# A change to a kernel

A Trainium2 kernel in Tile for eight cores. Each change is traced through the code before it is run; then its result is given, and at the end why.

## The inputs

From the reference program:

~~~python
kernel_name = 'mk_conv_preact_d2_conv_nchw32_r4_3a4aba'
~~~

The reference program's inputs, by name, type and shape, before any split over the cores:

~~~text
x: bfloat16 [8, 32, 128, 128]
L0_conv_weight: bfloat16 [32, 32, 3, 3]
L0_conv_bias: bfloat16 [32]
L1_conv_weight1: bfloat16 [32, 32, 36]
L1_conv_weight2: bfloat16 [32, 32, 36]
~~~

## The kernel

This version passes the check below.

~~~python
from contextlib import ExitStack
import numpy as np
from concourse import mybir
import concourse.bass as bass
from concourse.libnrt import PhysicalAddress, get_dma_mask_from_physical, logical_to_physical_core_id
A = mybir.AluOpType
AF = mybir.ActivationFunctionType
X = mybir.AxisListType.X
BF = mybir.dt.bfloat16
F32 = mybir.dt.float32
F16 = mybir.dt.float16
EPS = 1e-5
TAPS = [
    ((1, 1), [(0, 1.0)]),
    ((1, 2), [(15, 0.0317460335791111), (22, 0.9682539701461792)]),
    ((1, 0), [(18, 0.01587301678955555), (19, 0.01587301678955555), (25, 0.4841269850730896), (26, 0.4841269850730896)]),
    ((2, 1), [(16, 0.007936508394777775), (17, 0.02380952425301075), (23, 0.2420634925365448), (24, 0.726190447807312)]),
    ((0, 1), [(20, 0.02380952425301075), (21, 0.007936508394777775), (27, 0.726190447807312), (28, 0.2420634925365448)]),
]
def input_shard_spec():
    return {}
def _consts():
    k = np.arange(128)
    mg1 = (k[:, None] // 2 == k[None] // 2) / 16.0
    mg2 = ((k[:, None] % 32) // 2 == (k[None] % 32) // 2) / 64.0
    mi2 = (k[:, None] % 32 == k[None] % 32) / 32.0
    return np.concatenate([mg1, mg2, mi2], 1).astype(np.float32)
def kernel(tc, ins, outs):
    nc = tc.nc
    x, w0, b0, w1, w2 = (ins[k] for k in ("x", "L0_conv_weight", "L0_conv_bias", "L1_conv_weight1", "L1_conv_weight2"))
    o = outs[0]
    V, S, G, PE = nc.vector, nc.scalar, nc.gpsimd, nc.tensor
    ET = mybir.EngineType
    cn = nc.inline_tensor(_consts())
    with ExitStack() as es:
        sb = es.enter_context(tc.sbuf_pool(name="sb", bufs=1))
        tp = es.enter_context(tc.sbuf_pool(name="tp", bufs=2))
        t4 = es.enter_context(tc.sbuf_pool(name="t4", bufs=4))
        pc = es.enter_context(tc.tile_pool(name="pc", bufs=8, space=bass.MemoryType.PSUM))
        def T(shape, dt, name):
            return sb.tile(shape, dt, name=name)
        def bank():
            return pc.tile([128, 512], F32, name="pc")
        pid = nc.sync.partition_id()
        prev = (pid + 7) % 8
        nxt = (pid + 1) % 8
        es.enter_context(tc.manual_schedule(engines={ET.PE, ET.DVE, ET.Activation, ET.Pool, ET.SP}))
        wn0 = T([32, 32, 9], BF, "wn0")
        wn = T([64, 32, 36], BF, "wn")
        bn = T([32, 1], BF, "bn")
        cst = T([128, 384], F32, "cst")
        S.dma_start(out=wn0[:], in_=w0.rearrange("o i a b -> o i (a b)"))
        S.dma_start(out=bn[:], in_=b0.rearrange("(o u) -> o u", u=1))
        S.dma_start(out=cst[:], in_=cn[:, :])
        mg1, mg2, mi2 = (cst[:, 128 * i:128 * i + 128] for i in range(3))
        xq = [T([128, 22, 128], BF, f"xq{s}") for s in range(2)]
        xr = [T([128, 4, 8, 128], BF, f"xr{s}") for s in range(2)]
        xvs = [x[4 * s:4 * s + 4].rearrange("b c h w -> (b c) h w") for s in range(2)]
        xps = [x[4 * s:4 * s + 4].rearrange("b c h w -> c b h w") for s in range(2)]
        for s in range(2):
            nc.sync.dma_start(out=xq[s][:, 3:19, :], in_=xvs[s][:, bass.ds(pid * 16, 16), :])
        for s in range(2):
            nc.sync.dma_start(out=xq[s][:, 0:3, :], in_=xvs[s][:, bass.ds(prev * 16 + 13, 3), :])
            nc.sync.dma_start(out=xq[s][:, 19:22, :], in_=xvs[s][:, bass.ds(nxt * 16, 3), :])
            if s == 0:
                nc.sync.dma_start(out=wn[0:32], in_=w1[:, :, :])
                nc.sync.dma_start(out=wn[32:64], in_=w2[:, :, :])
        for s in range(2):
            d, xp = xr[s], xps[s]
            nc.sync.dma_start(out=d[0:32, :, 2:8, :], in_=xp[:, :, bass.ds(pid * 16, 6), :])
            nc.sync.dma_start(out=d[32:64], in_=xp[:, :, bass.ds(pid * 16 + 2, 8), :])
            nc.sync.dma_start(out=d[64:96], in_=xp[:, :, bass.ds(pid * 16 + 6, 8), :])
            nc.sync.dma_start(out=d[96:128, :, 0:6, :], in_=xp[:, :, bass.ds(pid * 16 + 10, 6), :])
            nc.sync.dma_start(out=d[0:32, :, 0:2, :], in_=xp[:, :, bass.ds(prev * 16 + 14, 2), :])
            nc.sync.dma_start(out=d[96:128, :, 6:8, :], in_=xp[:, :, bass.ds(nxt * 16, 2), :])
        epsb = T([128, 1], F32, "epsb")
        G.memset(epsb[:], EPS)
        warm = T([128, 1], F32, "warm")
        S.activation(warm[:], epsb[:], AF.Sqrt)
        ones = T([128, 128], F32, "ones")
        G.memset(ones[:], 1.0)
        ident = T([128, 128], F32, "ident")
        G.affine_select(out=ident[:], in_=ones[:], pattern=[[-1, 128]], base=0, channel_multiplier=1, compare_op=A.is_equal, fill=0.0)
        idb = T([128, 128], BF, "idb")
        G.tensor_copy(idb[:], ident[:])
        idh = T([32, 32], F16, "idh")
        G.tensor_copy(idh[:], ident[0:32, 0:32])
        sel = T([32, 4, 32], F32, "sel")
        G.tensor_copy(sel[:], ident[0:32, 0:32].unsqueeze(1).to_broadcast([32, 4, 32]))
        c1536 = T([128, 1], F32, "c1536")
        G.memset(c1536[:], 1536.0)
        zero = T([128, 64], F32, "zero")
        G.memset(zero[:], 0.0)
        Q = [T([128, 22, 130], F16, f"q{s}") for s in range(2)]
        Y = [T([128, 4, 8, 130], BF, f"y{s}") for s in range(2)]
        C1 = [T([128, 18, 130], BF, f"c1_{s}") for s in range(2)]
        RL = [T([128, 18, 130], BF, f"rl{s}") for s in range(2)]
        C2 = [T([128, 4, 512], BF, f"c2_{s}") for s in range(2)]
        for s in range(2):
            G.memset(Q[s][:, :, 0:130:129], 1536.0)
            G.memset(RL[s][:, :, 0:130:129], 0.0)
        sw1 = T([32, 1], F32, "sw1")
        V.tensor_reduce(out=sw1[:], in_=wn0[:].rearrange("p a b -> p (a b)"), axis=X, op=A.max, apply_absolute_value=True)
        dsw = T([32, 32], F32, "dsw")
        V.tensor_scalar(out=dsw[:], in0=ident[0:32, 0:32], scalar1=sw1[:], scalar2=None, op0=A.mult)
        psw = bank()
        PE.matmul(psw[:, 0:32], ones[0:32, :], dsw[:], start=True, stop=True)
        swb = T([128, 1], F32, "swb")
        V.reduce_max(out=swb[:], in_=psw[:, 0:32], axis=X)
        isw = T([128, 1], F32, "isw")
        V.reciprocal(out=isw[:], in_=swb[:])
        MAG = 12582912.0
        qf = T([32, 9, 32], F32, "qf")
        qn = T([32, 9, 32], F16, "qn")
        V.tensor_scalar(out=isw[:], in0=isw[:], scalar1=127.0, scalar2=None, op0=A.mult)
        V.tensor_scalar(out=qf[:], in0=wn0[:].rearrange("p i t -> p t i"), scalar1=isw[0:32, :], scalar2=MAG, op0=A.mult, op1=A.add)
        V.tensor_scalar(out=qf[:], in0=qf[:], scalar1=-MAG, scalar2=127.0, op0=A.add, op1=A.min)
        G.tensor_scalar(out=qn[:], in0=qf[:], scalar1=-127.0, scalar2=None, op0=A.max)
        pid_g = nc.gpsimd.partition_id()
        mtab = T([128, 2, 8], F32, "mtab")
        G.memset(mtab[:], 1.0)
        G.memset(mtab[:, 0, 0:1], 0.0)
        G.memset(mtab[:, 1, 7:8], 0.0)
        mk = T([128, 2], F32, "mk")
        G.tensor_copy(mk[:], mtab[:, :, bass.ds(pid_g, 1)].rearrange("p a u -> p (a u)"))
        cmk = T([128, 2], F32, "cmk")
        G.tensor_scalar(out=cmk[:], in0=mk[:], scalar1=-1.0, scalar2=1.0, op0=A.mult, op1=A.add)
        st1 = T([128, 2, 4], F32, "st1")
        own = [xq[s][:, 3:19, :].rearrange("p h w -> p (h w)") for s in range(2)]
        for s in range(2):
            f = [tp.tile([128, 1024], BF, name=f"fold{k}") for k in range(2)]
            ops = (A.max, A.min)
            for k in range(2):
                V.tensor_tensor(out=f[k][:], in0=own[s][:, 0:1024], in1=own[s][:, 1024:2048], op=ops[k])
            n = 512
            while n >= 128:
                for k in range(2):
                    V.tensor_tensor(out=f[k][:, 0:n], in0=f[k][:, 0:n], in1=f[k][:, n:2 * n], op=ops[k])
                n //= 2
            V.tensor_reduce(out=st1[:, s, 2:3], in_=f[0][:, 0:128], axis=X, op=A.max)
            V.tensor_reduce(out=st1[:, s, 3:4], in_=f[1][:, 0:128], axis=X, op=A.min)
        V.tensor_scalar(out=st1[:, :, 3], in0=st1[:, :, 3], scalar1=-1.0, scalar2=None, op0=A.mult)
        WL0 = T([128, 9, 32], F16, "WL0")
        WL = [T([128, 5, 32], BF, f"WLd{i}") for i in range(2)]
        def spread(dst, src, row, e, taps):
            p0 = bank()
            for t in range(taps):
                for g in range(4):
                    PE.matmul(p0[32 * g:32 * g + 32, 32 * t:32 * t + 32], src[row:row + 32, t, :], e, start=True, stop=True)
            S.activation(dst[:].rearrange("p t o -> p (t o)"), p0[:, 0:32 * taps], AF.Identity)
        for s in range(2):
            pf = bank()
            for j in range(16):
                PE.matmul(pf[:, 0:128], own[s][:, 128 * j:128 * j + 128], idb[:], start=j == 0, stop=j == 15)
            jk = tp.tile([128, 2048], BF, name="jk")
            S.activation(jk[:], own[s], AF.Square, scale=float(1.0 / np.sqrt(2048.0)), accum_out=st1[:, s, 1:2])
            fs = tp.tile([128, 128], F32, name="fs")
            S.activation(fs[:], pf[:, 0:128], AF.Identity, scale=1.0 / 2048)
            pm1 = bank()
            PE.matmul(pm1[:, 0:1], fs[:], ones[:, 0:1], start=True, stop=True)
            S.activation(st1[:, s, 0:1], pm1[:, 0:1], AF.Identity)
            if s == 0:
                spread(WL0, qn, 0, idh[:], 9)
        al1 = T([128, 8, 2, 4], F32, "al1")
        alg = [T([128, 8, 4, 2], F32, f"alg{s}") for s in range(2)]
        ali = [T([128, 8, 4, 6], F32, f"ali{s}") for s in range(2)]
        alj = [T([128, 8, 4, 2], F32, f"alj{s}") for s in range(2)]
        rb = [T([128, 8, 4, 512], BF, f"rb{s}") for s in range(2)]
        ob = [T([128, 4, 512], BF, f"ob{s}") for s in range(2)]
        bufs = [al1[:]] + [t[:] for l in (alg, ali, alj, rb) for t in l]
        cc = es.enter_context(tc.collective(replica_groups=[list(range(8))], shared_outs=bufs, sems=21))
        sem = list(cc.sems)
        def exch(al, st, k):
            cc.remote_dma_broadcast_einops(al, st, remote_sem=sem[k], repeat="R p f -> S p R f")
            cc.wait_inc(sem[k], 16, acquire=[al])
        def fl(ap):
            return ap.rearrange("p r a b -> p r (a b)")
        exch(fl(al1[:]), st1[:].rearrange("p s k -> p (s k)"), 0)
        acc = T([64, 5, 32], F32, "acc")
        kn = T([64, 5, 32], BF, "kn")
        for n in range(4):
            for t, (_, terms) in enumerate(TAPS):
                if n < len(terms):
                    k, c = terms[n]
                    dst = kn[:, t, :] if n == len(terms) - 1 else acc[:, t, :]
                    if n == 0:
                        V.tensor_scalar(out=dst, in0=wn[:, :, k], scalar1=c, scalar2=None, op0=A.mult)
                    else:
                        V.scalar_tensor_tensor(out=dst, in0=wn[:, :, k], scalar=c, in1=acc[:, t, :], op0=A.mult, op1=A.add)
        bq = T([32, 2], F32, "bq")
        V.reduce_sum(out=bq[:, 1:2], in_=qn[:].rearrange("p t i -> p (t i)"), axis=X)
        G.tensor_scalar(out=bq[:, 1:2], in0=bq[:, 1:2], scalar1=-1536.0, scalar2=None, op0=A.mult)
        G.tensor_copy(bq[:, 0:1], bn[:])
        def moments(pref, mat, al):
            n, k = al.shape[2], al.shape[3]
            pg = bank()
            PE.matmul(pg[:, 0:8 * n * k], mat, al.rearrange("p r s k -> p (r s k)"), start=True, stop=True)
            mm = T([128, n, 2], F32, pref + "mm")
            V.tensor_reduce(out=mm[:], in_=pg[:, 0:8 * n * k].rearrange("p (r s k) -> p s k r", r=8, s=n)[:, :, 0:2, :], axis=X, op=A.add)
            nv = T([128, n], F32, pref + "nv")
            V.tensor_tensor(out=nv[:], in0=mm[:, :, 0], in1=mm[:, :, 0], op=A.mult)
            V.tensor_tensor(out=nv[:], in0=mm[:, :, 1], in1=nv[:], op=A.subtract)
            sd = T([128, n], F32, pref + "sd")
            S.activation(sd[:], nv[:], AF.Sqrt, bias=epsb[:])
            return mm, sd
        def recip(pref, sd, n):
            r = T([128, n], F32, pref + "r")
            V.reciprocal(out=r[:], in_=sd[:])
            return r
        mx = T([128, 2, 2], F32, "mx")
        V.tensor_reduce(out=mx[:], in_=al1[:, :, :, 2:4].rearrange("p r s k -> p s k r"), axis=X, op=A.max)
        mm1, sd1 = moments("g1", mg1, al1[:])
        mean = mm1[:, :, 0]
        va = T([128, 2], F32, "va")
        vb = T([128, 2], F32, "vb")
        nm = T([128, 2], F32, "nm")
        V.tensor_tensor(out=va[:], in0=mx[:, :, 0], in1=mean, op=A.subtract)
        V.tensor_tensor(out=vb[:], in0=mx[:, :, 1], in1=mean, op=A.add)
        V.tensor_scalar(out=nm[:], in0=mean, scalar1=-1.0, scalar2=None, op0=A.mult)
        V.tensor_tensor(out=va[:], in0=va[:], in1=vb[:], op=A.max)
        r1 = recip("g1", sd1, 2)
        vm = T([128, 1], F32, "vm")
        V.tensor_tensor(out=va[:], in0=va[:], in1=r1[:], op=A.mult)
        V.tensor_tensor(out=vm[:], in0=va[:, 0:1], in1=va[:, 1:2], op=A.max)
        dg = T([128, 128], F32, "dg")
        V.tensor_scalar(out=dg[:], in0=ident[:], scalar1=vm[:], scalar2=None, op0=A.mult)
        pd = bank()
        PE.matmul(pd[:, 0:128], ones[:], dg[:], start=True, stop=True)
        sx = T([128, 1], F32, "sx")
        V.reduce_max(out=sx[:], in_=pd[:, 0:128], axis=X)
        isx = T([128, 1], F32, "isx")
        V.reciprocal(out=isx[:], in_=sx[:])
        qa = T([128, 2], F32, "qa")
        V.tensor_scalar(out=qa[:], in0=r1[:], scalar1=isx[:], scalar2=127.0, op0=A.mult, op1=A.mult)
        qb = T([128, 2], F32, "qb")
        for s in range(2):
            V.scalar_tensor_tensor(out=qb[:, s:s + 1], in0=nm[:, s:s + 1], scalar=qa[:, s:s + 1], in1=c1536[:], op0=A.mult, op1=A.add)
        qah = T([128, 2, 2], F32, "qah")
        qbh = T([128, 2, 2], F32, "qbh")
        for e in range(2):
            G.tensor_scalar(out=qah[:, e, :], in0=qa[:], scalar1=mk[:, e:e + 1], scalar2=None, op0=A.mult)
            G.tensor_scalar(out=qbh[:, e, :], in0=qb[:], scalar1=-1536.0, scalar2=mk[:, e:e + 1], op0=A.add, op1=A.mult)
            G.tensor_scalar(out=qbh[:, e, :], in0=qbh[:, e, :], scalar1=1536.0, scalar2=None, op0=A.add)
        pbq = bank()
        PE.matmul(pbq[:, 0:2], sel[:].rearrange("p g c -> p (g c)"), bq[:], start=True, stop=True)
        bqs = T([128, 2], F32, "bqs")
        S.activation(bqs[:], pbq[:, 0:2], AF.Identity)
        sc = T([128, 1], F32, "sc")
        G.tensor_scalar(out=sc[:], in0=sx[:], scalar1=swb[:], scalar2=1.0 / 16129.0, op0=A.mult, op1=A.mult)
        bcor = T([128, 1], F32, "bcor")
        G.tensor_scalar(out=bcor[:], in0=bqs[:, 1:2], scalar1=sc[:], scalar2=bqs[:, 0:1], op0=A.mult, op1=A.add)
        for i in range(2):
            spread(WL[i], kn, 32 * i, idb[32 * i:32 * i + 32, 32 * i:32 * i + 32], 5)
        def quant(s):
            for lo, hi, a, b in ((3, 19, qa[:, s:s + 1], qb[:, s:s + 1]), (0, 3, qah[:, 0, s:s + 1], qbh[:, 0, s:s + 1]), (19, 22, qah[:, 1, s:s + 1], qbh[:, 1, s:s + 1])):
                v = Q[s][:, lo:hi, 1:129]
                V.tensor_scalar(out=v, in0=xq[s][:, lo:hi, :], scalar1=a, scalar2=b, op0=A.mult, op1=A.add)
                V.tensor_scalar(out=v, in0=v, scalar1=1663.0, scalar2=1409.0, op0=A.min, op1=A.max)
        stg = [T([128, 4, 2], F32, f"stg{s}") for s in range(2)]
        bsg = [T([128, 4, 6], F32, f"bsg{s}") for s in range(2)]
        def ex2(st, bs):
            for i in range(4):
                V.bn_aggr(out=st[:, i, :], in_=bs[:, i, :])
            sq = tp.tile([128, 4], F32, name="sq")
            V.tensor_tensor(out=sq[:], in0=st[:, :, 0], in1=st[:, :, 0], op=A.mult)
            V.tensor_tensor(out=st[:, :, 1], in0=st[:, :, 1], in1=sq[:], op=A.add)
        def c0_mm(s, halo):
            p = [bank() for _ in range(4)]
            def taps(lo, hi):
                for t in range(lo, hi):
                    dy, dx = t // 3, t % 3
                    for i in range(4):
                        rows = slice(32 * i, 32 * i + 32)
                        for q in range(4):
                            b = 4 * q + dy
                            if halo:
                                rhs = Q[s][rows, b:b + 8, dx:dx + 128].rearrange("p (a two) w -> p a two w", two=2)[:, 0:4:3]
                            else:
                                rhs = Q[s][rows, b + 2:b + 6, dx:dx + 128]
                            PE.matmul(p[i][32 * q:32 * q + 32, :], WL0[rows, t, :], rhs, start=t == 0, stop=t == 8)
            return p, taps
        def c0_evac(p):
            cv = []
            for i in range(4):
                c = t4.tile([128, 4, 128], BF, name="cv")
                S.activation(c[:].rearrange("p a w -> p (a w)"), p[i][:], AF.Identity, bias=bcor[:], scale=sc[:])
                cv.append(c)
            return cv
        def c0_own(s, cv):
            for i in range(4):
                yo = Y[s][:, i, 2:6, 1:129]
                V.tensor_tensor(out=yo, in0=xr[s][:, i, 2:6, :], in1=cv[i][:], op=A.add)
                V.bn_stats(out=bsg[s][:, i, :], in_=yo)
            ex2(stg[s], bsg[s])
            exch(fl(alg[s][:]), stg[s][:].rearrange("p a b -> p (a b)"), 1 + s)
        def c0_halo(s, cv):
            for i in range(4):
                V.tensor_tensor(out=Y[s][:, i].rearrange("p (a two) w -> p a two w", two=2)[:, 0:4:3, :, 1:129],
                                in0=xr[s][:, i].rearrange("p (a two) w -> p a two w", two=2)[:, 0:4:3],
                                in1=cv[i][:].rearrange("p (a two) w -> p a two w", two=2), op=A.add)
            for e, row in ((0, 1), (1, 6)):
                g = slice(0, 32) if e == 0 else slice(96, 128)
                v = Y[s][g, :, row, 1:129]
                V.tensor_scalar(out=v, in0=v, scalar1=mk[g, e:e + 1], scalar2=None, op0=A.mult)
        W1s = [T([128, 4, 5, 32], BF, f"W1_{s}") for s in range(2)]
        mob = [T([128, 4, 2], BF, f"mob{s}") for s in range(2)]
        def gn2(s):
            mm, sd = moments(f"g2{s}", mg2, alg[s][:])
            G.tensor_tensor(out=Y[s][:, :, :, 0:130:129], in0=zero[:].rearrange("p (i a b) -> p i a b", i=4, b=2),
                            in1=mm[:, :, 0:1].unsqueeze(3).to_broadcast([128, 4, 8, 2]), op=A.add)
            for e in range(2):
                G.tensor_scalar(out=mob[s][:, :, e], in0=mm[:, :, 0], scalar1=cmk[:, e:e + 1], scalar2=None, op0=A.mult)
            r = recip(f"g2{s}", sd, 4)
            for i in range(4):
                if i < 2:
                    V.tensor_scalar(out=W1s[s][:, i], in0=WL[0][:], scalar1=r[:, i:i + 1], scalar2=None, op0=A.mult)
                else:
                    S.activation(W1s[s][:, i], WL[0][:], AF.Identity, scale=r[:, i:i + 1])
        def c1_own(s):
            p = [bank() for _ in range(4)]
            for t, ((dy, dx), _) in enumerate(TAPS):
                for q in range(4):
                    rows = slice(32 * q, 32 * q + 32)
                    for i in range(4):
                        last = t == 4 and q in (1, 2)
                        PE.matmul(p[q][32 * i:32 * i + 32, :], W1s[s][rows, i, t, :], Y[s][rows, i, 1 + dy:5 + dy, dx:dx + 128], start=t == 0, stop=last)
            for i in range(4):
                for q, t, e, c in ((0, 4, 0, 0), (3, 3, 1, 384)):
                    rows = slice(32 * q, 32 * q + 32)
                    PE.matmul(p[q][32 * i:32 * i + 32, c:c + 128], W1s[s][rows, i, t, :], mob[s][rows, i, e:e + 1].to_broadcast([32, 128]), start=False, stop=True)
            return p
        bsi = [T([128, 4, 6], F32, f"bsi{s}") for s in range(2)]
        def c1_post(s, p):
            for q in range(4):
                d = C1[s][:, 1 + 4 * q:5 + 4 * q, 1:129]
                S.activation(d, p[q][:].rearrange("p (a w) -> p a w", w=128), AF.Identity)
                V.bn_stats(out=bsi[s][:, q, :], in_=d)
            exch(fl(ali[s][:]), bsi[s][:].rearrange("p a b -> p (a b)"), 3 + s)
        def c1_halo(s):
            p = [bank() for _ in range(2)]
            for t, ((dy, dx), _) in enumerate(TAPS):
                for e, q, b in ((0, 0, 0), (1, 3, 5)):
                    rows = slice(32 * q, 32 * q + 32)
                    for i in range(4):
                        PE.matmul(p[e][32 * i:32 * i + 32, 0:128], W1s[s][rows, i, t, :], Y[s][rows, i, b + dy, dx:dx + 128], start=t == 0, stop=t == 4)
            for e in range(2):
                S.activation(C1[s][:, 17 * e, 1:129], p[e][:, 0:128], AF.Identity, scale=mk[:, e:e + 1])
        W2a = [T([128, 5, 32], BF, f"W2a{s}") for s in range(2)]
        W2b = [T([128, 5, 32], BF, f"W2b{s}") for s in range(2)]
        moi = [T([128, 2], BF, f"moi{s}") for s in range(2)]
        def in1(s):
            mv = T([128, 2], F32, f"imv{s}")
            V.bn_aggr(out=mv[:], in_=ali[s][:].rearrange("p r a b -> p (r a b)"))
            m = mv[:, 0:1]
            sd = T([128, 1], F32, f"isd{s}")
            S.activation(sd[:], mv[:, 1:2], AF.Sqrt, bias=epsb[:])
            G.tensor_scalar(out=C1[s][:, :, 0:130:129], in0=zero[:, 0:36].rearrange("p (a b) -> p a b", b=2), scalar1=m, scalar2=None, op0=A.add)
            G.tensor_scalar(out=moi[s][:], in0=cmk[:], scalar1=m, scalar2=None, op0=A.mult)
            nmk = T([128, 2], F32, f"nmk{s}")
            G.tensor_scalar(out=nmk[:], in0=mk[:], scalar1=m, scalar2=-1.0, op0=A.mult, op1=A.mult)
            V.tensor_scalar(out=RL[s][:, 1:17, 1:129], in0=C1[s][:, 1:17, 1:129], scalar1=m, scalar2=0.0, op0=A.subtract, op1=A.max)
            r = T([128, 1], F32, f"ir{s}")
            V.reciprocal(out=r[:], in_=sd[:])
            V.tensor_scalar(out=W2a[s][:], in0=WL[1][:], scalar1=r[:], scalar2=0.2, op0=A.mult, op1=A.mult)
            V.tensor_scalar(out=W2b[s][:], in0=WL[1][:], scalar1=r[:], scalar2=0.8, op0=A.mult, op1=A.mult)
            for e in range(2):
                V.tensor_scalar(out=RL[s][:, 17 * e, 1:129], in0=C1[s][:, 17 * e, 1:129], scalar1=nmk[:, e:e + 1], scalar2=0.0, op0=A.add, op1=A.max)
        stj = [T([128, 4, 2], F32, f"stj{s}") for s in range(2)]
        bsj = [T([128, 4, 6], F32, f"bsj{s}") for s in range(2)]
        def c2_mm(s):
            p = [bank() for _ in range(4)]
            n = 0
            for src, w in ((C1[s], W2a[s]), (RL[s], W2b[s])):
                for t, ((dy, dx), _) in enumerate(TAPS):
                    for i in range(4):
                        rows = slice(32 * i, 32 * i + 32)
                        for q in range(4):
                            PE.matmul(p[i][32 * q:32 * q + 32, :], w[rows, t, :], src[rows, 4 * q + dy:4 * q + dy + 4, dx:dx + 128], start=n == 0, stop=n == 9 and q in (1, 2))
                    n += 1
            for i in range(4):
                rows = slice(32 * i, 32 * i + 32)
                for q, t, e, c in ((0, 4, 0, 0), (3, 3, 1, 384)):
                    PE.matmul(p[i][32 * q:32 * q + 32, c:c + 128], W2a[s][rows, t, :], moi[s][rows, e:e + 1].to_broadcast([32, 128]), start=False, stop=True)
            return p
        def c2_post(s, p):
            for i in range(4):
                S.activation(C2[s][:, i, :], p[i][:], AF.Identity)
                V.bn_stats(out=bsj[s][:, i, :], in_=C2[s][:, i, :])
            ex2(stj[s], bsj[s])
            exch(fl(alj[s][:]), stj[s][:].rearrange("p a b -> p (a b)"), 5 + s)
        def in2(s):
            mm, sd = moments(f"i2{s}", mi2, alj[s][:])
            r = recip(f"i2{s}", sd, 4)
            ab = T([128, 3, 4], F32, f"jab{s}")
            V.tensor_scalar(out=ab[:, 0, :], in0=r[:], scalar1=0.8, scalar2=None, op0=A.mult)
            V.scalar_tensor_tensor(out=ab[:, 1, :], in0=mm[:, :, 0], scalar=-0.8, in1=r[:], op0=A.mult, op1=A.mult)
            V.tensor_scalar(out=ab[:, 2, :], in0=r[:], scalar1=0.2, scalar2=None, op0=A.mult)
            for i in range(4):
                rl = t4.tile([128, 512], BF, name="rl2")
                c = C2[s][:, i, :]
                c2 = t4.tile([128, 512], BF, name="c2n")
                S.activation(rl[:], c, AF.Relu, bias=ab[:, 1, i:i + 1], scale=ab[:, 0, i:i + 1])
                V.tensor_scalar(out=c2[:], in0=c, scalar1=mm[:, i, 0:1], scalar2=ab[:, 2, i:i + 1], op0=A.subtract, op1=A.mult)
                c2v = c2[:].rearrange("p (a w) -> p a w", w=128)
                V.tensor_tensor(out=c2v, in0=c2v, in1=Y[s][:, i, 2:6, 1:129], op=A.add)
                V.tensor_tensor(out=ob[s][:, i, :], in0=c2[:], in1=rl[:], op=A.add)
        def gather(s):
            ov = o[4 * s:4 * s + 4].rearrange("i c (r q a) w -> r q c i (a w)", r=8, q=4)
            def store(src, r):
                for q in range(4):
                    nc.sync.dma_start(out=ov[r, q], in_=src[32 * q:32 * q + 32])
            for arm in tc.SwitchCoreId([ET.Pool, ET.SP]):
                lg = arm.logical
                r = lg % 8
                base = lg - r
                dphys = logical_to_physical_core_id(base, arm.node_id_4, trn_type="TRN2")
                pa = PhysicalAddress.from_phys(dphys)
                mask = get_dma_mask_from_physical(arm.pa.phys, dphys)
                if r == 0:
                    store(ob[s][:], 0)
                    for q in range(1, 8):
                        sp = logical_to_physical_core_id(base + q, arm.node_id_4, trn_type="TRN2")
                        tot = bin(get_dma_mask_from_physical(sp, dphys)).count("1")
                        cc.wait_inc(sem[7 + 7 * s + q - 1], tot, acquire=[rb[s][:, q]])
                        store(rb[s][:, q], q)
                else:
                    cc.remote_dma(rb[s][:, r].rearrange("p a b -> p (a b)"), ob[s][:].rearrange("p a b -> p (a b)"), remote_sem=sem[7 + 7 * s + r - 1], pid=pa.pnc, routing_id=pa.rid, dma_engine_mask=mask)
        quant(0)
        pa_, ta = c0_mm(0, False)
        ta(0, 9)
        quant(1)
        cva = c0_evac(pa_)
        ph, th = c0_mm(0, True)
        th(0, 9)
        c0_own(0, cva)
        cvh = c0_evac(ph)
        pb_, tb = c0_mm(1, False)
        tb(0, 9)
        c0_halo(0, cvh)
        cvb = c0_evac(pb_)
        gn2(0)
        pbh, tbh = c0_mm(1, True)
        tbh(0, 5)
        pa1 = c1_own(0)
        tbh(5, 9)
        c0_own(1, cvb)
        c1_post(0, pa1)
        c1_halo(0)
        cvbh = c0_evac(pbh)
        c0_halo(1, cvbh)
        in1(0)
        pa2 = c2_mm(0)
        gn2(1)
        pb1 = c1_own(1)
        c2_post(0, pa2)
        c1_post(1, pb1)
        c1_halo(1)
        in2(0)
        in1(1)
        pb2 = c2_mm(1)
        c2_post(1, pb2)
        in2(1)
        gather(0)
        gather(1)
~~~

## The check

Each version is built for the chip and then run in the instruction-level simulator with its race detector on. The run must end, and the outputs must be finite and agree with the reference within bounds. A version can fail by a data race, a semaphore race, a deadlock, NaN or inf, wrong values, a read of memory that it has not written, or a refusal by the build. The simulator fills memory that was never written with NaN and refuses most reads of bytes that still belong to an earlier tile. Tile gives a tile its slot at its first write; tiles of one tag take their slots in the order in which the code first writes them, while other ready work may be reordered; a deadlock over slots is found when the kernel is built.

## Change 1, to the kernel above

~~~diff
--- before.py
+++ after.py
@@ -22,8 +22,8 @@
 def _consts():
     k = np.arange(128)
     mg1 = (k[:, None] // 2 == k[None] // 2) / 16.0
-    mg2 = ((k[:, None] % 32) // 2 == (k[None] % 32) // 2) / 64.0
-    mi2 = (k[:, None] % 32 == k[None] % 32) / 32.0
+    mg2 = ((k[:, None] % 32) // 2 == (k[None] % 32) // 2) / (64.0 * 512)
+    mi2 = (k[:, None] % 32 == k[None] % 32) / (32.0 * 512)
     return np.concatenate([mg1, mg2, mi2], 1).astype(np.float32)
 def kernel(tc, ins, outs):
     nc = tc.nc
@@ -45,6 +45,15 @@
         prev = (pid + 7) % 8
         nxt = (pid + 1) % 8
         es.enter_context(tc.manual_schedule(engines={ET.PE, ET.DVE, ET.Activation, ET.Pool, ET.SP}))
+        al1 = T([128, 8, 2, 4], F32, "al1")
+        alg = [T([128, 8, 4, 2], F32, f"alg{s}") for s in range(2)]
+        ali = [T([128, 8, 4, 6], F32, f"ali{s}") for s in range(2)]
+        alj = [T([128, 8, 4, 2], F32, f"alj{s}") for s in range(2)]
+        rb = [T([128, 8, 4, 512], BF, f"rb{s}") for s in range(2)]
+        ob = [T([128, 4, 512], BF, f"ob{s}") for s in range(2)]
+        bufs = [al1[:]] + [t[:] for l in (alg, ali, alj, rb) for t in l]
+        cc = es.enter_context(tc.collective(replica_groups=[list(range(8))], shared_outs=bufs, sems=35))
+        sem = list(cc.sems)
         wn0 = T([32, 32, 9], BF, "wn0")
         wn = T([64, 32, 36], BF, "wn")
         bn = T([32, 1], BF, "bn")
@@ -65,14 +74,19 @@
             if s == 0:
                 nc.sync.dma_start(out=wn[0:32], in_=w1[:, :, :])
                 nc.sync.dma_start(out=wn[32:64], in_=w2[:, :, :])
-        for s in range(2):
-            d, xp = xr[s], xps[s]
-            nc.sync.dma_start(out=d[0:32, :, 2:8, :], in_=xp[:, :, bass.ds(pid * 16, 6), :])
-            nc.sync.dma_start(out=d[32:64], in_=xp[:, :, bass.ds(pid * 16 + 2, 8), :])
-            nc.sync.dma_start(out=d[64:96], in_=xp[:, :, bass.ds(pid * 16 + 6, 8), :])
-            nc.sync.dma_start(out=d[96:128, :, 0:6, :], in_=xp[:, :, bass.ds(pid * 16 + 10, 6), :])
-            nc.sync.dma_start(out=d[0:32, :, 0:2, :], in_=xp[:, :, bass.ds(prev * 16 + 14, 2), :])
-            nc.sync.dma_start(out=d[96:128, :, 6:8, :], in_=xp[:, :, bass.ds(nxt * 16, 2), :])
+        def load_xr(after):
+            for s in range(2):
+                d, xp = xr[s], xps[s]
+                for n, (dst, src) in enumerate((
+                        (d[0:32, :, 2:8, :], xp[:, :, bass.ds(pid * 16, 6), :]),
+                        (d[32:64], xp[:, :, bass.ds(pid * 16 + 2, 8), :]),
+                        (d[64:96], xp[:, :, bass.ds(pid * 16 + 6, 8), :]),
+                        (d[96:128, :, 0:6, :], xp[:, :, bass.ds(pid * 16 + 10, 6), :]),
+                        (d[0:32, :, 0:2, :], xp[:, :, bass.ds(prev * 16 + 14, 2), :]),
+                        (d[96:128, :, 6:8, :], xp[:, :, bass.ds(nxt * 16, 2), :]))):
+                    i = nc.sync.dma_start(out=dst, in_=src)
+                    if s == 0 and n == 0:
+                        tc.add_manual_dep(i.ins, after.ins.name, mybir.DependencyInfo(mybir.DependencyClass.Sync, mybir.DependencyReason.DATA), reason="the small exchange goes ahead of these loads")
         epsb = T([128, 1], F32, "epsb")
         G.memset(epsb[:], EPS)
         warm = T([128, 1], F32, "warm")
@@ -111,11 +125,22 @@
         V.reciprocal(out=isw[:], in_=swb[:])
         MAG = 12582912.0
         qf = T([32, 9, 32], F32, "qf")
-        qn = T([32, 9, 32], F16, "qn")
+        qn = T([32, 10, 32], F16, "qn")
         V.tensor_scalar(out=isw[:], in0=isw[:], scalar1=127.0, scalar2=None, op0=A.mult)
         V.tensor_scalar(out=qf[:], in0=wn0[:].rearrange("p i t -> p t i"), scalar1=isw[0:32, :], scalar2=MAG, op0=A.mult, op1=A.add)
         V.tensor_scalar(out=qf[:], in0=qf[:], scalar1=-MAG, scalar2=127.0, op0=A.add, op1=A.min)
-        G.tensor_scalar(out=qn[:], in0=qf[:], scalar1=-127.0, scalar2=None, op0=A.max)
+        G.tensor_scalar(out=qn[:, 0:9, :], in0=qf[:], scalar1=-127.0, scalar2=None, op0=A.max)
+        qs = T([32, 32], F32, "qs")
+        V.tensor_reduce(out=qs[:], in_=qn[:, 0:9, :].rearrange("p t i -> p i t"), axis=X, op=A.add)
+        V.tensor_scalar(out=qn[:, 9, :], in0=qs[:], scalar1=-1.0, scalar2=None, op0=A.mult)
+        off = T([128, 512], F16, "off")
+        G.memset(off[:], 1536.0)
+        bnf = T([32, 1], F32, "bnf")
+        G.tensor_copy(bnf[:], bn[:])
+        pbq = bank()
+        PE.matmul(pbq[:, 0:1], sel[:].rearrange("p g c -> p (g c)"), bnf[:], start=True, stop=True)
+        bcor = T([128, 1], F32, "bcor")
+        S.activation(bcor[:], pbq[:, 0:1], AF.Identity)
         pid_g = nc.gpsimd.partition_id()
         mtab = T([128, 2, 8], F32, "mtab")
         G.memset(mtab[:], 1.0)
@@ -125,6 +150,8 @@
         G.tensor_copy(mk[:], mtab[:, :, bass.ds(pid_g, 1)].rearrange("p a u -> p (a u)"))
         cmk = T([128, 2], F32, "cmk")
         G.tensor_scalar(out=cmk[:], in0=mk[:], scalar1=-1.0, scalar2=1.0, op0=A.mult, op1=A.add)
+        cmq = T([128, 2], F32, "cmq")
+        G.tensor_scalar(out=cmq[:], in0=cmk[:], scalar1=1536.0, scalar2=None, op0=A.mult)
         st1 = T([128, 2, 4], F32, "st1")
         own = [xq[s][:, 3:19, :].rearrange("p h w -> p (h w)") for s in range(2)]
         for s in range(2):
@@ -140,8 +167,13 @@
             V.tensor_reduce(out=st1[:, s, 2:3], in_=f[0][:, 0:128], axis=X, op=A.max)
             V.tensor_reduce(out=st1[:, s, 3:4], in_=f[1][:, 0:128], axis=X, op=A.min)
         V.tensor_scalar(out=st1[:, :, 3], in0=st1[:, :, 3], scalar1=-1.0, scalar2=None, op0=A.mult)
-        WL0 = T([128, 9, 32], F16, "WL0")
+        WL0 = T([128, 10, 32], F16, "WL0")
         WL = [T([128, 5, 32], BF, f"WLd{i}") for i in range(2)]
+        junk = T([128, 512], BF, "junk")
+        G.memset(junk[:], 0.0)
+        def warmup(p, n):
+            for _ in range(n):
+                PE.matmul(p[:], junk[:, 0:128], junk[:], start=True, stop=True)
         def spread(dst, src, row, e, taps):
             p0 = bank()
             for t in range(taps):
@@ -160,16 +192,7 @@
             PE.matmul(pm1[:, 0:1], fs[:], ones[:, 0:1], start=True, stop=True)
             S.activation(st1[:, s, 0:1], pm1[:, 0:1], AF.Identity)
             if s == 0:
-                spread(WL0, qn, 0, idh[:], 9)
-        al1 = T([128, 8, 2, 4], F32, "al1")
-        alg = [T([128, 8, 4, 2], F32, f"alg{s}") for s in range(2)]
-        ali = [T([128, 8, 4, 6], F32, f"ali{s}") for s in range(2)]
-        alj = [T([128, 8, 4, 2], F32, f"alj{s}") for s in range(2)]
-        rb = [T([128, 8, 4, 512], BF, f"rb{s}") for s in range(2)]
-        ob = [T([128, 4, 512], BF, f"ob{s}") for s in range(2)]
-        bufs = [al1[:]] + [t[:] for l in (alg, ali, alj, rb) for t in l]
-        cc = es.enter_context(tc.collective(replica_groups=[list(range(8))], shared_outs=bufs, sems=21))
-        sem = list(cc.sems)
+                spread(WL0, qn, 0, idh[:], 10)
         def exch(al, st, k):
             cc.remote_dma_broadcast_einops(al, st, remote_sem=sem[k], repeat="R p f -> S p R f")
             cc.wait_inc(sem[k], 16, acquire=[al])
@@ -187,10 +210,6 @@
                         V.tensor_scalar(out=dst, in0=wn[:, :, k], scalar1=c, scalar2=None, op0=A.mult)
                     else:
                         V.scalar_tensor_tensor(out=dst, in0=wn[:, :, k], scalar=c, in1=acc[:, t, :], op0=A.mult, op1=A.add)
-        bq = T([32, 2], F32, "bq")
-        V.reduce_sum(out=bq[:, 1:2], in_=qn[:].rearrange("p t i -> p (t i)"), axis=X)
-        G.tensor_scalar(out=bq[:, 1:2], in0=bq[:, 1:2], scalar1=-1536.0, scalar2=None, op0=A.mult)
-        G.tensor_copy(bq[:, 0:1], bn[:])
         def moments(pref, mat, al):
             n, k = al.shape[2], al.shape[3]
             pg = bank()
@@ -208,7 +227,8 @@
             V.reciprocal(out=r[:], in_=sd[:])
             return r
         mx = T([128, 2, 2], F32, "mx")
-        V.tensor_reduce(out=mx[:], in_=al1[:, :, :, 2:4].rearrange("p r s k -> p s k r"), axis=X, op=A.max)
+        mxi = V.tensor_reduce(out=mx[:], in_=al1[:, :, :, 2:4].rearrange("p r s k -> p s k r"), axis=X, op=A.max)
+        load_xr(mxi)
         mm1, sd1 = moments("g1", mg1, al1[:])
         mean = mm1[:, :, 0]
         va = T([128, 2], F32, "va")
@@ -235,37 +255,43 @@
         qb = T([128, 2], F32, "qb")
         for s in range(2):
             V.scalar_tensor_tensor(out=qb[:, s:s + 1], in0=nm[:, s:s + 1], scalar=qa[:, s:s + 1], in1=c1536[:], op0=A.mult, op1=A.add)
-        qah = T([128, 2, 2], F32, "qah")
-        qbh = T([128, 2, 2], F32, "qbh")
-        for e in range(2):
-            G.tensor_scalar(out=qah[:, e, :], in0=qa[:], scalar1=mk[:, e:e + 1], scalar2=None, op0=A.mult)
-            G.tensor_scalar(out=qbh[:, e, :], in0=qb[:], scalar1=-1536.0, scalar2=mk[:, e:e + 1], op0=A.add, op1=A.mult)
-            G.tensor_scalar(out=qbh[:, e, :], in0=qbh[:, e, :], scalar1=1536.0, scalar2=None, op0=A.add)
-        pbq = bank()
-        PE.matmul(pbq[:, 0:2], sel[:].rearrange("p g c -> p (g c)"), bq[:], start=True, stop=True)
-        bqs = T([128, 2], F32, "bqs")
-        S.activation(bqs[:], pbq[:, 0:2], AF.Identity)
         sc = T([128, 1], F32, "sc")
-        G.tensor_scalar(out=sc[:], in0=sx[:], scalar1=swb[:], scalar2=1.0 / 16129.0, op0=A.mult, op1=A.mult)
-        bcor = T([128, 1], F32, "bcor")
-        G.tensor_scalar(out=bcor[:], in0=bqs[:, 1:2], scalar1=sc[:], scalar2=bqs[:, 0:1], op0=A.mult, op1=A.add)
+        V.tensor_scalar(out=sc[:], in0=sx[:], scalar1=swb[:], scalar2=1.0 / 16129.0, op0=A.mult, op1=A.mult)
         for i in range(2):
             spread(WL[i], kn, 32 * i, idb[32 * i:32 * i + 32, 32 * i:32 * i + 32], 5)
         def quant(s):
-            for lo, hi, a, b in ((3, 19, qa[:, s:s + 1], qb[:, s:s + 1]), (0, 3, qah[:, 0, s:s + 1], qbh[:, 0, s:s + 1]), (19, 22, qah[:, 1, s:s + 1], qbh[:, 1, s:s + 1])):
+            def p1(lo, hi, act):
+                v, i = Q[s][:, lo:hi, 1:129], xq[s][:, lo:hi, :]
+                if act:
+                    S.activation(v, i, AF.Identity, scale=qa[:, s:s + 1], bias=qb[:, s:s + 1])
+                else:
+                    V.tensor_scalar(out=v, in0=i, scalar1=qa[:, s:s + 1], scalar2=qb[:, s:s + 1], op0=A.mult, op1=A.add)
+            def p2(lo, hi):
                 v = Q[s][:, lo:hi, 1:129]
-                V.tensor_scalar(out=v, in0=xq[s][:, lo:hi, :], scalar1=a, scalar2=b, op0=A.mult, op1=A.add)
                 V.tensor_scalar(out=v, in0=v, scalar1=1663.0, scalar2=1409.0, op0=A.min, op1=A.max)
+            def mask(lo, hi, e):
+                v = Q[s][:, lo:hi, 1:129]
+                V.tensor_scalar(out=v, in0=v, scalar1=mk[:, e:e + 1], scalar2=cmq[:, e:e + 1], op0=A.mult, op1=A.add)
+            if s == 0:
+                p1(14, 22, True)
+                p1(0, 14, False)
+                p2(0, 14)
+                mask(0, 3, 0)
+                p2(14, 22)
+                mask(19, 22, 1)
+            else:
+                p1(0, 22, True)
+                p2(0, 22)
+                mask(0, 3, 0)
+                mask(19, 22, 1)
         stg = [T([128, 4, 2], F32, f"stg{s}") for s in range(2)]
-        bsg = [T([128, 4, 6], F32, f"bsg{s}") for s in range(2)]
-        def ex2(st, bs):
-            for i in range(4):
-                V.bn_aggr(out=st[:, i, :], in_=bs[:, i, :])
-            sq = tp.tile([128, 4], F32, name="sq")
-            V.tensor_tensor(out=sq[:], in0=st[:, :, 0], in1=st[:, :, 0], op=A.mult)
-            V.tensor_tensor(out=st[:, :, 1], in0=st[:, :, 1], in1=sq[:], op=A.add)
-        def c0_mm(s, halo):
+        def xbias(s, halo):
+            for i in range(4):
+                v = xr[s][:, i].rearrange("p (a two) w -> p a two w", two=2)[:, 0:4:3] if halo else xr[s][:, i, 2:6, :]
+                G.tensor_scalar(out=v, in0=v, scalar1=bcor[:], scalar2=None, op0=A.add)
+        def c0_mm(s, halo, warm=0):
             p = [bank() for _ in range(4)]
+            warmup(p[0], warm)
             def taps(lo, hi):
                 for t in range(lo, hi):
                     dy, dx = t // 3, t % 3
@@ -273,31 +299,27 @@
                         rows = slice(32 * i, 32 * i + 32)
                         for q in range(4):
                             b = 4 * q + dy
-                            if halo:
+                            if t == 9:
+                                rhs = off[rows, :]
+                            elif halo:
                                 rhs = Q[s][rows, b:b + 8, dx:dx + 128].rearrange("p (a two) w -> p a two w", two=2)[:, 0:4:3]
                             else:
                                 rhs = Q[s][rows, b + 2:b + 6, dx:dx + 128]
-                            PE.matmul(p[i][32 * q:32 * q + 32, :], WL0[rows, t, :], rhs, start=t == 0, stop=t == 8)
+                            PE.matmul(p[i][32 * q:32 * q + 32, :], WL0[rows, t, :], rhs, start=t == 0, stop=t == 9)
             return p, taps
-        def c0_evac(p):
-            cv = []
-            for i in range(4):
-                c = t4.tile([128, 4, 128], BF, name="cv")
-                S.activation(c[:].rearrange("p a w -> p (a w)"), p[i][:], AF.Identity, bias=bcor[:], scale=sc[:])
-                cv.append(c)
-            return cv
-        def c0_own(s, cv):
-            for i in range(4):
-                yo = Y[s][:, i, 2:6, 1:129]
-                V.tensor_tensor(out=yo, in0=xr[s][:, i, 2:6, :], in1=cv[i][:], op=A.add)
-                V.bn_stats(out=bsg[s][:, i, :], in_=yo)
-            ex2(stg[s], bsg[s])
+        def c0_own(s, p, i):
+            yo = Y[s][:, i, 2:6, 1:129]
+            V.scalar_tensor_tensor(out=yo, in0=p[i][:].rearrange("p (a w) -> p a w", w=128), scalar=sc[:], in1=xr[s][:, i, 2:6, :],
+                                   op0=A.mult, op1=A.add, accum_out=stg[s][:, i, 0:1])
+            jk = t4.tile([128, 4, 128], BF, name="jk4")
+            S.activation(jk[:], yo, AF.Square, accum_out=stg[s][:, i, 1:2])
+        def c0_exch(s):
             exch(fl(alg[s][:]), stg[s][:].rearrange("p a b -> p (a b)"), 1 + s)
-        def c0_halo(s, cv):
-            for i in range(4):
-                V.tensor_tensor(out=Y[s][:, i].rearrange("p (a two) w -> p a two w", two=2)[:, 0:4:3, :, 1:129],
-                                in0=xr[s][:, i].rearrange("p (a two) w -> p a two w", two=2)[:, 0:4:3],
-                                in1=cv[i][:].rearrange("p (a two) w -> p a two w", two=2), op=A.add)
+        def c0_halo(s, p):
+            for i in range(4):
+                for e in range(2):
+                    V.scalar_tensor_tensor(out=Y[s][:, i, 6 * e:6 * e + 2, 1:129], in0=p[i][:, 256 * e:256 * e + 256].rearrange("p (a w) -> p a w", w=128),
+                                           scalar=sc[:], in1=xr[s][:, i, 6 * e:6 * e + 2, :], op0=A.mult, op1=A.add)
             for e, row in ((0, 1), (1, 6)):
                 g = slice(0, 32) if e == 0 else slice(96, 128)
                 v = Y[s][g, :, row, 1:129]
@@ -316,8 +338,9 @@
                     V.tensor_scalar(out=W1s[s][:, i], in0=WL[0][:], scalar1=r[:, i:i + 1], scalar2=None, op0=A.mult)
                 else:
                     S.activation(W1s[s][:, i], WL[0][:], AF.Identity, scale=r[:, i:i + 1])
-        def c1_own(s):
+        def c1_own(s, warm=0):
             p = [bank() for _ in range(4)]
+            warmup(p[0], warm)
             for t, ((dy, dx), _) in enumerate(TAPS):
                 for q in range(4):
                     rows = slice(32 * q, 32 * q + 32)
@@ -366,9 +389,9 @@
             for e in range(2):
                 V.tensor_scalar(out=RL[s][:, 17 * e, 1:129], in0=C1[s][:, 17 * e, 1:129], scalar1=nmk[:, e:e + 1], scalar2=0.0, op0=A.add, op1=A.max)
         stj = [T([128, 4, 2], F32, f"stj{s}") for s in range(2)]
-        bsj = [T([128, 4, 6], F32, f"bsj{s}") for s in range(2)]
-        def c2_mm(s):
+        def c2_mm(s, warm=0):
             p = [bank() for _ in range(4)]
+            warmup(p[0], warm)
             n = 0
             for src, w in ((C1[s], W2a[s]), (RL[s], W2b[s])):
                 for t, ((dy, dx), _) in enumerate(TAPS):
@@ -384,9 +407,9 @@
             return p
         def c2_post(s, p):
             for i in range(4):
-                S.activation(C2[s][:, i, :], p[i][:], AF.Identity)
-                V.bn_stats(out=bsj[s][:, i, :], in_=C2[s][:, i, :])
-            ex2(stj[s], bsj[s])
+                S.activation(C2[s][:, i, :], p[i][:], AF.Identity, accum_out=stj[s][:, i, 0:1])
+                jk = t4.tile([128, 512], BF, name="jk5")
+                V.scalar_tensor_tensor(out=jk[:], in0=C2[s][:, i, :], scalar=1.0, in1=C2[s][:, i, :], op0=A.mult, op1=A.mult, accum_out=stj[s][:, i, 1:2])
             exch(fl(alj[s][:]), stj[s][:].rearrange("p a b -> p (a b)"), 5 + s)
         def in2(s):
             mm, sd = moments(f"i2{s}", mi2, alj[s][:])
@@ -400,7 +423,7 @@
                 c = C2[s][:, i, :]
                 c2 = t4.tile([128, 512], BF, name="c2n")
                 S.activation(rl[:], c, AF.Relu, bias=ab[:, 1, i:i + 1], scale=ab[:, 0, i:i + 1])
-                V.tensor_scalar(out=c2[:], in0=c, scalar1=mm[:, i, 0:1], scalar2=ab[:, 2, i:i + 1], op0=A.subtract, op1=A.mult)
+                (G if i else V).tensor_scalar(out=c2[:], in0=c, scalar1=mm[:, i, 0:1], scalar2=ab[:, 2, i:i + 1], op0=A.subtract, op1=A.mult)
                 c2v = c2[:].rearrange("p (a w) -> p a w", w=128)
                 V.tensor_tensor(out=c2v, in0=c2v, in1=Y[s][:, i, 2:6, 1:129], op=A.add)
                 V.tensor_tensor(out=ob[s][:, i, :], in0=c2[:], in1=rl[:], op=A.add)
@@ -424,41 +447,48 @@
                         cc.wait_inc(sem[7 + 7 * s + q - 1], tot, acquire=[rb[s][:, q]])
                         store(rb[s][:, q], q)
                 else:
-                    cc.remote_dma(rb[s][:, r].rearrange("p a b -> p (a b)"), ob[s][:].rearrange("p a b -> p (a b)"), remote_sem=sem[7 + 7 * s + r - 1], pid=pa.pnc, routing_id=pa.rid, dma_engine_mask=mask)
+                    cc.remote_dma(rb[s][:, r].rearrange("p a b -> p (a b)"), ob[s][:].rearrange("p a b -> p (a b)"), remote_sem=sem[7 + 7 * s + r - 1], pid=pa.pnc, routing_id=pa.rid, dma_engine_mask=mask, local_sem=sem[21 + 7 * s + r - 1])
+                    if s == 1:
+                        for z in range(2):
+                            cc.wait_inc(sem[21 + 7 * z + r - 1], bin(mask).count("1"), acquire_for_writing=[ob[z][:]], block_collective=True)
         quant(0)
-        pa_, ta = c0_mm(0, False)
-        ta(0, 9)
+        xbias(0, False)
+        xbias(0, True)
+        xbias(1, False)
+        pa_, ta = c0_mm(0, False, warm=5)
+        ta(0, 10)
+        ph, th = c0_mm(0, True)
+        th(0, 10)
         quant(1)
-        cva = c0_evac(pa_)
-        ph, th = c0_mm(0, True)
-        th(0, 9)
-        c0_own(0, cva)
-        cvh = c0_evac(ph)
+        for i in range(4):
+            c0_own(0, pa_, i)
+        c0_exch(0)
+        xbias(1, True)
         pb_, tb = c0_mm(1, False)
-        tb(0, 9)
-        c0_halo(0, cvh)
-        cvb = c0_evac(pb_)
+        tb(0, 10)
+        c0_halo(0, ph)
         gn2(0)
-        pbh, tbh = c0_mm(1, True)
-        tbh(0, 5)
-        pa1 = c1_own(0)
-        tbh(5, 9)
-        c0_own(1, cvb)
+        pa1 = c1_own(0, warm=3)
+        for i in range(3):
+            c0_own(1, pb_, i)
         c1_post(0, pa1)
         c1_halo(0)
-        cvbh = c0_evac(pbh)
-        c0_halo(1, cvbh)
+        c0_own(1, pb_, 3)
+        c0_exch(1)
+        pbh, tbh = c0_mm(1, True)
+        tbh(0, 10)
         in1(0)
+        gn2(1)
         pa2 = c2_mm(0)
-        gn2(1)
+        c0_halo(1, pbh)
         pb1 = c1_own(1)
         c2_post(0, pa2)
         c1_post(1, pb1)
+        in2(0)
+        gather(0)
         c1_halo(1)
-        in2(0)
         in1(1)
-        pb2 = c2_mm(1)
+        pb2 = c2_mm(1, warm=3)
         c2_post(1, pb2)
         in2(1)
-        gather(0)
         gather(1)
~~~

### Trace

1. Hunks in order.
 - `mg2`, `mi2` gain a factor 1/512.
 - The exchange tiles and the collective move up; sems go from 21 to 35.
 - The `xr` loads become `load_xr(after)`, the first one with a manual dependency.
 - `qn` and `WL0` gain a tenth tap; `qs`, `off`, `bnf` and a new early `pbq`/`bcor` appear.
 - `cmq` and `junk`/`warmup` are new; `bq`, `qah`, `qbh`, `bqs` go.
 - `quant` splits work over S and V and masks afterwards; `xbias` edits `xr` on G.
 - `c0_evac` and `ex2` go; sums come from `accum_out`, with new tags `jk4` and `jk5`.
 - `in2` uses G for i = 1..3.
 - `gather` gets `local_sem` 21..34 and waits on it. The tail is reordered.

2. Normalisation. `stg[:, i, 0]` is now a sum over 4·128 = 512 values and `stg[:, i, 1]` a sum of squares. `mg2` adds 2 channels × 4 blocks on partitions, and `moments` adds over r = 8, giving 64·512 values, which matches `(64.0 * 512)`. `mi2` covers 4·8·512, and `(32.0 * 512)` matches. `mm[...,1] - mm[...,0]²` is the variance in both. `mg1` still takes means: `fs` has 1/2048 and Square has scale 1/sqrt(2048). The statistics agree.

3. Does tap 9 cancel the 1536 offset? `qs[o,i]` adds nine integers of at most 127, so |qs| ≤ 1143, exact in F16. `spread(WL0, qn, 0, idh, 10)` uses columns 0..319 of 512 and yields [i, t, o]. `off[rows, :]` is 1536, so the added term is −1536·Σw. The old code had the same value as `bq[:,1]·sc`. `stop=t == 9`, and every call now reaches 10: `ta(0,10)`, `th(0,10)`, `tb(0,10)`, `tbh(0,10)`. The bias arrives once, by `xbias`: rows 2:6 and pairs 0 and 3 (rows 0,1,6,7), for both s. All rows are covered once.

4. `bcor` early: `sel` and `bnf` are written by G before the matmul; out row g·32+c gets `bn[c]`. `pbq[:,0:1]` is written and only that column is read. The removed names `bqs`, `bq`, `qah` and `cv` have lost their readers too.

5. `quant`. For s = 0, `p1(14,22,True)` runs on S and `p1(0,14,False)` on V, then clamps cover 0:14 and 14:22. Masks: mk = 1 gives v·1+0; mk = 0 gives v·0+1536. Halo rows hold wrapped real data, finite. `mask(0,3,0)` follows `p2(0,14)`, and `mask(19,22,1)` follows `p2(14,22)`. Values lie between 1409 and 1663, where F16 spacing is 1, so rounding to integers is kept.

6. Does the delayed `load_xr` close a cycle? The first load waits for `mxi`, which reads `al1`, acquired by exchange 0. That exchange needs `st1`, hence `xq` only, whose loads are ahead on SP along with `wn`. Nothing in `st1` needs `xr`. `xbias` reads `xr` after the loads in the text. The argument order `(i.ins, after.ins.name)` makes the later DMA depend on the earlier reduction; the other direction would contradict the reason string, and the builder is not printed.

7. PSUM slots, 8, in first-write order: psw 0, pbq 1, pf 2, pm1 3, p0 4, pf 5, pm1 6, pg 7, pd 0, spreads 1 and 2, `pa_` 3–6, `ph` 7,0,1,2. `pb_` takes 3–6 after `c0_own(0)` on V. gn2(0)'s pg takes 7 after `c0_halo(0)`. `pa1` takes 0,1,2 and 7; slot 7 is gn2(0)'s pg, freed by its reduction, which stands ahead of `c1_post(0)` on V and needs no `pa1`. `c1_halo(0)` takes 3 and 4, `pb_[0]` and `pb_[1]`, freed by the loop of `c0_own(1, pb_, i)`, which stands ahead of `c1_post(0)` on V and S. `pbh` takes 5 (`pb_[2]`, freed by the same loop), 0, 1, 2 (`pa1[0]` to `pa1[2]`, freed in `c1_post(0)`). pg for gn2(1) takes 7; `pa2` takes 3,4,6 and then 7. Slot 7 is gn2(1)'s pg, freed by its reduction on V, which comes before `c2_post(0)`. `pb1` takes 5,0,1,2, all freed by `c0_halo(1)`. No wait points backwards.

8. `warmup(p[0], n)` writes all 128 partitions with start and stop from `junk`, set by G. The real groups then start with `start=t == 0` on every quadrant, which clears the bits again. The Trainium skill's PSUM page says a first matmul clears written bits over its bank and quadrants, so zeros do not matter. Each bank keeps one row tile (`p[i]` with rows i, `p[q]` with rows q), after a full-array matmul that MATMUL order puts first.

9. Operands. `c0_own` and `c0_halo` read one PSUM tensor and one SBUF tensor on V. The halo halves 256e match rows 6e:6e+2. G touches SBUF only in `xbias` and `in2`. `accum_out` columns are F32, and all four i are written before `c0_exch`: for s = 1, i = 0..2 and then 3, then the exchange. `jk4` and `jk5` are written and never read, which costs nothing but space.

10. gn2(1) now precedes `c0_halo(1)`. It writes columns 0 and 129 of `Y[1]`; the halo writes 1:129. Disjoint. `c1_own(1)` follows both.

11. `gather(0)` ahead of `c1_halo(1)`: core 0 blocks Pool/SP for seven blocks. Peers send after `in2(0)`, which needs exchange 5. Core 0 has issued exchanges 5 and 4 before it blocks, so no peer's send in `gather(0)` waits on something behind the block. Each peer r sends `ob[0]`, then in s = 1 waits on sems 21+r−1 and 28+r−1, each incremented by one DMA. Highest index 21+7+6 = 34 < 35; the range 7..20 stays separate. The expected count is the mask's population, as in the receiving wait.

12. Space. Big tiles, bytes per partition: xq 11264, xr 16384, Q 11440, Y 16640, C1+RL 18720, C2 8192, rb 65536, ob 8192: 156368. wn0, wn, cst 4416; ones, ident, idb, sel 1792; qf, qn 1792; tp 17408: 181776. WL0, WL, acc, kn, dg 2752; W1s, W2 3840; t4 four tags 16384; off, junk 2048; exchange tiles 2816: 209616. Small tiles at 32-byte rounding: about 2848, plus 112 of rounding on Q, C1, RL: 212576. The limit of 224 − 16 ≈ 208 KiB (the SBUF page) is about 212,800. It fits by a few hundred bytes. Coarser rounding of small tiles would overrun; the printed lines do not show it.

13. Weighing: arithmetic, slots and semaphore counts all close. The riskiest new access is `pa1[3]` in the slot of gn2(0)'s pg, closed by the reduction standing before `c1_post(0, pa1)`. The remaining doubts are the thin space margin and the builder's treatment of the local-semaphore waits. The forecast is a pass.

Verdict before the run: it passes the check (chance of passing: 71 in 100).

### Result

The version passed the check.

## Why change 1 passed

A near version failed with a semaphore race:

~~~text
concourse.bass_interp.WorkerRaceCondition: Worker process crashed during simulation: 2 (exit code 1), 3 (exit code 1), 5 (exit code 1), 6 (exit code 1), 7 (exit code 1), 8 (exit code 1)
Worker 2 raised bass_rust.SemaphoreRace: Pool (I-24931) clears semaphore 122:collective_21_88 from 16 to 0 but is not ordered after these increments of it, which may then land after it:
Pool (I-1702) (incremented it to 16)
(The other workers' errors are in this exception's `raised`, and on stderr.)
~~~

From that version to this one (the hunks that bear on the fault; 8 others are left out):

~~~diff
--- before.py
+++ after.py
@@ -446,12 +449,15 @@
                 else:
                     cc.remote_dma(rb[s][:, r].rearrange("p a b -> p (a b)"), ob[s][:].rearrange("p a b -> p (a b)"), remote_sem=sem[7 + 7 * s + r - 1], pid=pa.pnc, routing_id=pa.rid, dma_engine_mask=mask, local_sem=sem[21 + 7 * s + r - 1])
+                    if s == 1:
+                        for z in range(2):
+                            cc.wait_inc(sem[21 + 7 * z + r - 1], bin(mask).count("1"), acquire_for_writing=[ob[z][:]], block_collective=True)
+        quant(0)
         xbias(0, False)
         xbias(0, True)
         xbias(1, False)
-        quant(0)
         pa_, ta = c0_mm(0, False, warm=5)
-        ta(0, 9)
+        ta(0, 10)
         ph, th = c0_mm(0, True)
-        th(0, 9)
+        th(0, 10)
         quant(1)
         for i in range(4):
~~~

The fragile place is the new `local_sem=sem[21 + 7 * s + r - 1]`. Each sending core's DMA increments this semaphore, and the collective's semaphores are cleared at the end, so the clear must be ordered after that increment.

The near version had the `local_sem` but no wait naming it. The message names the clear: "Pool (I-24931) clears semaphore 122:collective_21_88 from 16 to 0", not ordered after "Pool (I-1702) (incremented it to 16)". For r = 1, s = 0 the index is 21 + 0 + 0 = 21, so I-1702 is likely that core's `cc.remote_dma` in `gather(0)`.

This version adds `cc.wait_inc(sem[21 + 7 * z + r - 1], bin(mask).count("1"), acquire_for_writing=[ob[z][:]], block_collective=True)` for z = 0 and 1. A default `wait_inc` only announces a count; this flag makes it a Pool wait, and announced counts are also waited for at kernel end. Pool therefore passes the full count before its clear. Nothing later writes `ob`, so the buffer list alone would order nothing. Which of the two waits suffices was not run.

The rule comes from the message and the tools' settled behaviour. In the starting kernel no `local_sem` was given, so there was no such increment.

On a chip. No chip run of this version is shown, and a pass in the simulator leaves that open.

The trace in hindsight. Step 11 comes nearest: it gives sems 21 to 34, one DMA each, and a wait equal to the mask's population. It never asks what the wait is for, so the closing clear is missed, and step 13 ranks `pa1[3]` as the riskiest access instead.

A false statement, step 11: "core 0 blocks Pool/SP for seven blocks". Core 0's `cc.wait_inc` has no `block_collective` and holds no engine by itself: Pool goes on, and SP waits only at the stores that read `rb[s][:, q]`. The half about Pool is false.

Recounted and right: 512 per sum, |qs| ≤ 1143, slots, 212576 bytes, a few hundred spare. Steps 6 and 12 left the dependency's direction and the tile rounding to the builder; the build and run settle that neither fails here.

To carry over. When a remote DMA gains a `local_sem`, check that every core which sends has a wait for that semaphore's full count, ordered ahead of the clear at kernel end.
